# A change to a kernel

A Trainium2 kernel in raw Bass. Each change is traced through the code before it is run; then its result is given, and at the end why.

## The inputs

From the reference program:

~~~python
kernel_name = 'mk_gps_d2_gnn_r8_f0ffe3'
~~~

The reference program's inputs, by name, type and shape:

~~~text
x: float32 [3125, 512]
src: int32 [53125]
dst: int32 [53125]
edge_attr_32: float32 [53125, 32]
edge_attr_4: float32 [53125, 4]
L0_gnn_Wk: float32 [512, 512]
L0_gnn_bk: float32 [512]
L0_gnn_Wq: float32 [512, 512]
L0_gnn_bq: float32 [512]
L0_gnn_Wv: float32 [512, 512]
L0_gnn_bv: float32 [512]
L0_gnn_Wff: float32 [512, 512]
L0_gnn_bff: float32 [512]
L0_mix_qkv_w: float32 [1536, 512]
L0_mix_qkv_b: float32 [1536]
L0_mix_out_w: float32 [512, 512]
L0_mix_out_b: float32 [512]
L0_mix_ln_gamma: float32 [512]
L0_mix_ln_beta: float32 [512]
L0_ffn_Wg: float32 [512, 8]
L0_ffn_bg: float32 [8]
L0_ffn_W1: float32 [8, 512, 256]
L0_ffn_b1: float32 [8, 256]
L0_ffn_W2: float32 [8, 256, 512]
L0_ffn_b2: float32 [8, 512]
L1_gnn_W_pre0: float32 [128, 128]
L1_gnn_b_pre0: float32 [128]
L1_gnn_W_pre1: float32 [128, 128]
L1_gnn_W_nd0: float32 [128, 128]
L1_gnn_b_nd0: float32 [128]
L1_gnn_W_nd1: float32 [128, 128]
L1_gnn_W_g1: float32 [256, 256]
L1_gnn_b_g1: float32 [256]
L1_gnn_W_g2: float32 [256, 256]
L1_gnn_b_g2: float32 [256]
L1_gnn_W_f1: float32 [32, 32]
L1_gnn_W_f2: float32 [32, 512]
L1_gnn_W_s1: float32 [384, 32]
L1_gnn_W_s2: float32 [32, 512]
L1_gnn_W_o0: float32 [128, 128]
L1_gnn_b_o0: float32 [128]
L1_gnn_W_o1: float32 [128, 128]
L1_mix_W_qkv: float32 [1536, 512]
L1_mix_W_proj: float32 [512, 512]
L1_mix_b_proj: float32 [512]
L1_ffn_Wg: float32 [512, 16]
L1_ffn_bg: float32 [16]
L1_ffn_We: float32 [16, 512, 512]
L1_ffn_be: float32 [16, 512]
~~~

## The kernel

This version passes the check below. Parts that the changes do not touch are left out, as marked.

~~~python
from contextlib import ExitStack
import concourse.bass as bass
from concourse import mybir
F32 = mybir.dt.float32
I32 = mybir.dt.int32
BF16 = mybir.dt.bfloat16
F16 = mybir.dt.float16
ALU = mybir.AluOpType
ACT = mybir.ActivationFunctionType
AX = mybir.AxisListType.X
RMAX = bass.bass_isa.ReduceOp.max
P = 128
N = 3125
D = 512
NT = -(-N // P)
NP = NT * P
E = 53125
EU = 16
ET = -(-E // (P * EU)) * EU
EB = ET // EU
EH = EU // 2
U = 5
NB = NT // U
H = 8
DH = D // H
KC = D // P
ACCW = D + H
SPARE = NP
ACCR = NP + P
NACC = 2
QF = 256
NX0 = 8
NX1 = 16
XS = (2 * NP + NX0 * (P - 1)) // P
XO = -(-XS // 4) * 4
HID = 32
STATS = 7
ST = (ET * P + NT * (P - 1)) // P
SB = 20
SN = ST // SB
SQ = SB // 4
SS = SB // 2
# ... lines 43 to 48 stand in the diff
def need(eng, sem, value):
    if isinstance(value, int) and value <= 0:
        return
    eng.wait_ge(sem, value)
def last_tile(n):
    return isinstance(n, int) and n == NT - 1
def last_pass(b):
    return isinstance(b, int) and b == EB - 1
def passes(eng, count, body):
    body(0)
    if count > 2:
        with eng.Fori(1, count - 1) as i:
            body(i)
    body(count - 1)
class Stage:
    def __init__(self, nc, name):
        self.nc, self.name, self.ctx, self.sems = nc, name, ExitStack(), []
    def __enter__(self):
        self.ctx.__enter__()
        return self
    def __exit__(self, *a):
        if self.sems:
            self.nc.clear_and_free_semaphores(self.sems)
            self.nc.all_engine_barrier()
        return self.ctx.__exit__(*a)
    def sb(self, name, shape, dt=F32):
        return self.ctx.enter_context(self.nc.sbuf_tensor(f"{self.name}_{name}", shape, dt))
    def ps(self, name, shape, dt=F32):
        return self.ctx.enter_context(self.nc.psum_tensor(f"{self.name}_{name}", shape, dt))
    def sem(self, name):
        self.sems.append(self.nc.alloc_semaphore(name=f"{self.name}_{name}"))
        return self.sems[-1]
class Steps:
    def __init__(self, eng, sem, per_pass):
        self.eng, self.sem, self.per_pass, self.base, self.k = eng, sem, per_pass, 0, 0
    def begin(self, i):
        self.base, self.k = i * self.per_pass, 0
    def did(self, ins):
        self.k += 1
        ins.then_inc(self.sem, 1)
    def wait(self):
        self.eng.wait_ge(self.sem, self.base + self.k)
    def end(self):
        assert self.k == self.per_pass, (self.k, self.per_pass)
def norm_factors(vec, s_step, at, keep, tmp, eps=1e-5):
    even, odd = keep.stats[:, :, 1], keep.stats[:, :, 4]
    vec.tensor_tensor(keep.mean[:], even, odd, ALU.add).then_inc(s_step, 1)
    vec.tensor_tensor(tmp[:, 0, :], even, odd, ALU.subtract).then_inc(s_step, 1)
    vec.tensor_tensor(tmp[:, 1, :], keep.stats[:, :, 2], keep.stats[:, :, 5], ALU.add).then_inc(s_step, 1)
    vec.wait_ge(s_step, at + 3)
    vec.tensor_scalar(keep.mean[:], keep.mean[:], 0.5, None, ALU.mult).then_inc(s_step, 1)
    vec.scalar_tensor_tensor(tmp[:, 0, :], tmp[:, 0, :], 0.25, tmp[:, 0, :], ALU.mult, ALU.mult).then_inc(s_step, 1)
    vec.tensor_scalar(tmp[:, 1, :], tmp[:, 1, :], 1.0 / D, eps, ALU.mult, ALU.add).then_inc(s_step, 1)
    vec.wait_ge(s_step, at + 6)
    vec.tensor_tensor(keep.rstd[:], tmp[:, 0, :], tmp[:, 1, :], ALU.add).then_inc(s_step, 1)
    return at + STATS
def lead_rows(vec, s_t, node, count, spare, go, ints):
    vec.tensor_scalar(go[:, 0, :], count[:], 1.0, None, ALU.min).then_inc(s_t, 1)
    vec.tensor_scalar(go[:, 1, :], node[:], -1.0, spare[:], ALU.mult, ALU.add).then_inc(s_t, 1)
    vec.wait_ge(s_t, 2)
    vec.tensor_tensor(go[:, 0, :], go[:, 0, :], go[:, 1, :], ALU.mult).then_inc(s_t, 1)
    vec.wait_ge(s_t, 3)
    vec.tensor_tensor(go[:, 0, :], go[:, 0, :], node[:], ALU.add).then_inc(s_t, 1)
    vec.wait_ge(s_t, 4)
    vec.tensor_copy(ints[:], go[:, 0, :]).then_inc(s_t, 1)
def clear_sums(act, s_z, zero, acc, width):
    for rows in acc:
        rows = rows.rearrange("(p r) w -> p (r w)", p=P)
        for r in range(0, ACCR // P, 2):
            act.dma_start(rows[:, r * width:(r + 2) * width], zero[:, 0:2 * width]).then_inc(s_z, 16)
    return 16 * NACC * (ACCR // P // 2)
def load_consts(nc, io, keep):
    with Stage(nc, "consts") as s:
        ints = s.sb("ints", [P, 2, ET], I32)
        digits, lines = s.sb("digits", [P, 2, ET], I32), s.sb("lines", [P, 2, ET], BF16)
        tmp = s.sb("tmp", [P, 2, NT])
        s_c, s_i, s_f, s_w, s_st, s_v, s_r = (s.sem(n) for n in (
            "consts", "ints", "floats", "row_out", "stats", "steps", "powers"))
        s_x = [s.sem(f"x{b}") for b in range(NB)]
        with nc.Block() as block:
# ... lines 129 to 173 left out
def sort_keys(vec, s_k, s_key, s_cnt, sort, keep):
    wide = [P, NT, ET]
# ... lines 176 to 187 left out
    def rank():
        vec.wait_ge(s_k, 3)
        vec.tensor_tensor_scan(sort.rank[:].rearrange("p g t -> p (g t)"), sort.member[:].rearrange("p g t -> p (g t)"),
                               sort.zero[:].broadcast_to([P, NT * ET]), 0.0, ALU.add, ALU.add).then_inc(s_k, 1)
    def totals():
        vec.wait_ge(s_k, 4)
        vec.tensor_copy(sort.upto[:, 1:NT + 1], sort.rank[:, :, ET - 1]).then_inc(s_k, 1)
        vec.memset(sort.upto[:, 0:1], 0.0).then_inc(s_k, 1)
        vec.wait_ge(s_k, 6)
        vec.tensor_tensor(sort.total[:], sort.upto[:, 1:NT + 1], sort.upto[:, 0:NT], ALU.subtract).then_inc(s_k, 1)
    def bases(before, count):
        vec.wait_ge(s_cnt, 1)
        vec.tensor_scalar(sort.padded[:], count, P - 1.0, None, ALU.add).then_inc(s_k, 1)
        vec.tensor_tensor(sort.base[:], before, sort.upto[:, 0:NT], ALU.subtract).then_inc(s_k, 1)
        vec.wait_ge(s_k, 8)
        vec.tensor_scalar(sort.padded[:], sort.padded[:], -P, None, ALU.bitwise_and).then_inc(s_k, 1)
        vec.wait_ge(s_k, 10)
        vec.tensor_copy(sort.size[:], sort.padded[:]).then_inc(s_k, 1)
        vec.wait_ge(s_k, 11)
        vec.tensor_tensor_scan(sort.start[:], sort.size[:], sort.zero[:].broadcast_to([P, NT]), 0.0, ALU.add, ALU.add).then_inc(s_k, 1)
        vec.wait_ge(s_k, 12)
        vec.tensor_tensor(sort.start[:], sort.start[:], sort.size[:], ALU.subtract).then_inc(s_k, 1)
        vec.wait_ge(s_k, 13)
        vec.scalar_tensor_tensor(sort.base[:], sort.base[:], -1.0, sort.start[:], ALU.add, ALU.add).then_inc(s_k, 1)
    def place(c):
        cols = slice(SORT_W * c, SORT_W * (c + 1))
        at = 14 + PLACE_STEPS * c
        vec.wait_ge(s_k, at)
        vec.tensor_tensor(sort.work[:], sort.rank[:, :, cols], sort.base[:].unsqueeze(2).broadcast_to([P, NT, SORT_W]),
                          ALU.add).then_inc(s_k, 1)
        vec.wait_ge(s_k, at + 1)
        vec.tensor_tensor(sort.work[:], sort.work[:], sort.member[:, :, cols], ALU.mult).then_inc(s_k, 1)
        vec.wait_ge(s_k, at + 2)
        vec.tensor_reduce(sort.pos[:, cols], sort.work[:].rearrange("p g t -> p t g"), AX, ALU.add).then_inc(s_k, 1)
    def rows(c):
        cols = slice(SORT_W * c, SORT_W * (c + 1))
        at = 14 + PLACE_STEPS * c + 3
        vec.wait_ge(s_k, at)
        vec.tensor_copy(sort.hi[:, cols], sort.pos[:, cols]).then_inc(s_k, 1)
        vec.wait_ge(s_k, at + 1)
        vec.tensor_scalar(sort.lane[:, cols], sort.hi[:, cols], P - 1, None, ALU.bitwise_and).then_inc(s_k, 1)
        vec.tensor_scalar(sort.hi[:, cols], sort.hi[:, cols], -P, None, ALU.bitwise_and).then_inc(s_k, 1)
        vec.wait_ge(s_k, at + 3)
        vec.tensor_scalar(sort.pos[:, cols], sort.lane[:, cols], float(ST), None, ALU.mult).then_inc(s_k, 1)
        vec.wait_ge(s_k, at + 4)
        vec.scalar_tensor_tensor(sort.row[:, cols], sort.hi[:, cols], 1.0 / P, sort.pos[:, cols], ALU.mult, ALU.add).then_inc(s_k, 1)
    def owners():
        at = 14 + PLACE_STEPS * SORT_C
        vec.wait_ge(s_k, at)
        vec.tensor_scalar(sort.start[:], sort.start[:], 1.0 / P, None, ALU.mult).then_inc(s_k, 1)
        vec.wait_ge(s_k, at + 1)
        span = [1, ST, NT]
        vec.tensor_tensor(sort.reached[0:1], sort.tiles[0:1].unsqueeze(2).broadcast_to(span),
                          sort.start[0:1].unsqueeze(1).broadcast_to(span), ALU.is_ge).then_inc(s_k, 1)
        vec.wait_ge(s_k, at + 2)
        vec.tensor_reduce(sort.owner[0:1], sort.reached[0:1], AX, ALU.add).then_inc(s_k, 1)
        vec.wait_ge(s_k, at + 3)
        vec.tensor_scalar(keep.owner[0:1], sort.owner[0:1], -1.0, None, ALU.add).then_inc(s_k, 1)
    return member, rank, totals, bases, place, rows, owners
def front0(nc, io, keep):
    with Stage(nc, "f0") as s:
        sort = keep.sort
        W = s.sb("w", [P, KC, 3 * D])
        bias, bq, bkv = s.sb("bias", [P, 3, D]), s.sb("bq", [P, KC]), s.sb("bkv", [P, 2, D])
        gamma, beta = s.sb("gamma", [P, KC]), s.sb("beta", [P, KC])
        half, upper = s.sb("half", [P, 2]), s.sb("upper", [P, P])
        ones, zeros = s.sb("ones", [P, P]), s.sb("zeros", [P, D])
        xn, xh, xnT, xhT = s.sb("xn", [P, D]), s.sb("xh", [P, D]), s.sb("xnT", [P, 3, D]), s.sb("xhT", [P, 2, D])
        rows, xin = s.sb("rows", [P, 3, D]), s.sb("xin", [P, 2, D])
        y, e, v = s.sb("y", [P, 2, D]), s.sb("e", [P, 2, D]), s.sb("v", [P, D])
        loc_l = s.sb("loc_l", [ST // 4, 4, P], BF16)
        sort.row = s.sb("row", [P, ET], I32)
        sort.groups, sort.zero = s.sb("groups", [P, NT]), s.sb("zero", [P, 1])
        sort.upto, sort.total, sort.base, sort.size, sort.start = (s.sb(n, [P, NT + 1 if n == "upto" else NT]) for n in (
            "upto", "total", "base", "size", "start"))
        sort.padded = s.sb("padded", [P, NT], I32)
        tpn, tph = s.ps("tpn", [P, D]), s.ps("tph", [P, D])
        acc = [s.ps(f"acc{k}", [P, D]) for k in range(3)]
        pkv, pks, pcnt = s.ps("pkv", [P, D]), s.ps("pks", [P, D]), s.ps("pcnt", [P, D])
        s_w, s_wm = [s.sem(f"weights{k}") for k in range(3)], [s.sem(f"mixer_weights{k}") for k in range(3)]
        s_b, s_gb, s_const, s_key, s_empty = (s.sem(n) for n in ("biases", "norm_biases", "constants", "keys", "slots_empty"))
        s_xn, s_xh, s_tp, s_xT, s_xhT, s_mm, s_rows = (s.sem(n) for n in (
            "normed", "normed_twice", "transposed", "xT", "xhT", "products", "rows"))
        s_store = [s.sem(f"rows_out{w}") for w in range(3)]
        s_hstore = [s.sem(f"xhT_out{k}") for k in range(2)]
# ... lines 273 to 279 stand in the diff
        s_mix, s_y, s_e, s_el, s_v, s_kv, s_q, s_end = (s.sem(n) for n in (
            "mixer_products", "sums", "exps", "elu", "values", "kv", "q_out", "blocks"))
        STEPS = 14 + PLACE_STEPS * SORT_C + 4
        with nc.Block() as block:
            @block.sync
            def _(sp):
                sp.dma_start(sort.key[:], io["dst_sort"][:, :]).then_inc(s_key, 16)
                sp.dma_start(sort.idx[:], io["src_rows"][:, :]).then_inc(s_key, 16)
                sp.dma_start(sort.groups[:], io["groups"][:, :]).then_inc(s_key, 16)
                sp.dma_start(gamma[:], io["gamma"][:, :]).then_inc(s_gb, 16)
                sp.dma_start(beta[:], io["beta"][:, :]).then_inc(s_gb, 16)
                for k in range(3):
                    sp.dma_start(W[:, :, D * k:D * (k + 1)], io["w_att"][k].rearrange("(c p) n -> p c n", p=P)).then_inc(s_w[k], 16)
                    if k == 0:
                        sp.dma_start(bias[:], io["b_att"].rearrange("p (k n) -> p k n", k=3)).then_inc(s_bias, 16)
                sp.dma_start(io["slots"].rearrange("(p t) k -> p (t k)", p=P), io["empty"][:, :]).then_inc(s_empty, 16)
                for dst, src in ((bq[:], io["bq_mix0"][:, :]), (bkv[:], io["bkv_mix0"].rearrange("p (k n) -> p k n", k=2)),
                                 (half[:], io["half"][:, :])):
                    sp.dma_start(dst, src).then_inc(s_b, 16)
                def tables(i):
                    for j in range(U):
                        n = U * i + j
                        sp.wait_ge(s_xhT, n + 1)
                        sp.dma_start(io["xhT"][n], xhT[:, (0, 1, 0, 1, 1)[j], :]).then_inc(s_hstore[(0, 1, 0, 1, 1)[j]], 16)
                        for w in range(3):
                            sp.wait_ge(s_rows, 3 * n + w + 1)
                            sp.dma_start(io["att_rows"][w][bass.ds(n * P, P), :], rows[:, w, :]).then_inc(s_store[w], 16)
                passes(sp, NB, tables)
                for w in range(3):
                    sp.wait_ge(s_mm, 3 * (NT - 1) + w + 1)
                    sp.dma_start(W[:, :, D * w:D * (w + 1)],
                                 io["w_mix0"][:, D * w:D * (w + 1)].rearrange("(c p) n -> p c n", p=P)).then_inc(s_wm[w], 16)
                sp.wait_ge(s_hstore[0], 16 * 2 * NB)
                sp.wait_ge(s_hstore[1], 16 * 3 * NB)
                for w in range(3):
                    sp.wait_ge(s_store[w], 16 * NT)
                def node_tile(n, k):
                    need(sp, s_mix, 3 * (n - 1))
                    sp.dma_start(xin[:, k, :], io["xhT"][n]).then_inc(s_x[k], 16)
                def queries(i):
                    rows = io["att_rows"][0].rearrange("(t p) f -> p t f", p=P)[:, U * i:U * (i + 1), :]
                    sp.dma_start(keep.Q[:, U * i:U * (i + 1), :], rows).then_inc(s_q_in, 16)
                node_tile(0, 0)
                node_tile(1, 1)
                sp.wait_ge(s_k, STEPS)
                for i in range(NB):
                    queries(i)
                with sp.Fori(1, NT // 2) as i:
# ... lines 328 to 335 stand in the diff
                sp.wait_ge(s_q_in, 16 * NB)
                sp.wait_ge(s_line_out, 16)
            @block.gpsimd
            def _(pool):
                pool.dma_start(upper[:], io["upper"][:, :]).then_inc(s_up, 16)
                pool.dma_start(sort.tiles[:], io["tiles"][0:1, :]).then_inc(s_up, 16)
                pool.wait_ge(s_empty, 16)
# ... lines 343 to 351 stand in the diff
                vec.memset(ones[:], 1.0).then_inc(s_const, 1)
                vec.memset(zeros[:], 0.0).then_inc(s_const, 1)
                member, rank, totals, bases, place, placed, owners = sort_keys(vec, s_k, s_key, s_cnt0, sort, keep)
                def norms(n):
                    need(vec, s_tp, 2 * n)
                    need(vec, s_res, n)
                    vec.tensor_scalar(xn[:], keep.X[:, n, :], keep.mean[:, bass.ds(n, 1)],
                                      keep.rstd[:, bass.ds(n, 1)], ALU.subtract, ALU.mult).then_inc(s_xn, 1)
                    vec.wait_ge(s_xn, n + 1)
                    vec.tensor_scalar(xh[:], xn[:], keep.rstd2[:, bass.ds(n, 1)], None, ALU.mult).then_inc(s_xh, 1)
                    vec.tensor_tensor(keep.X[:, n, :], keep.X[:, n, :], xn[:], ALU.add).then_inc(s_res, 1)
                def order(n):
                    if n == 0:
                        member()
                    elif n == 1:
                        rank()
                    elif n == 2:
                        totals()
                    elif n == 3:
                        bases(pcnt[:, 0:NT], pcnt[:, NT:2 * NT])
                    elif n < 4 + SORT_C // 2:
                        for c in (2 * (n - 4), 2 * (n - 4) + 1):
                            place(c)
                            placed(c)
                    elif n == 4 + SORT_C // 2:
                        owners()
                norms(0)
                vec.wait_ge(s_bias, 16)
                def tables(i):
                    for j in range(U):
                        n = U * i + j
                        if not last_tile(n):
                            norms(n + 1)
                        if isinstance(n, int) and n < 2 * U:
                            order(n)
                        for w in range(3):
                            vec.wait_ge(s_mm, 3 * n + w + 1)
                            need(vec, s_store[w], 16 * n)
                            vec.tensor_tensor(rows[:, w, :], acc[w][:], bias[:, w, :], ALU.add).then_inc(s_rows, 1)
                tables(0)
                tables(1)
                with vec.Fori(2, NB - 1) as i:
                    tables(i)
                tables(NB - 1)
                vec.wait_ge(s_b, 48)
                def mix_sums(b):
                    vec.wait_ge(s_mix, 3 * b + 1)
                    need(vec, s_kv, b)
                    need(vec, s_q, 16 * b)
                    vec.tensor_tensor(y[:, 0, :].rearrange("p (c n) -> p c n", c=KC),
                                      acc[0][:].rearrange("p (c n) -> p c n", c=KC),
                                      bq[:].unsqueeze(2).broadcast_to([P, KC, P]), ALU.add).then_inc(s_y, 1)
                    vec.wait_ge(s_mix, 3 * b + 2)
                    vec.tensor_tensor(y[:, 1, :], acc[1][:], bkv[:, 0, :], ALU.add).then_inc(s_y, 1)
                def mix_values(b):
                    vec.wait_ge(s_mix, 3 * b + 3)
                    vec.tensor_tensor(v[:], acc[2][:], bkv[:, 1, :], ALU.add).then_inc(s_v, 1)
                def mix_elu(b, last):
                    vec.wait_ge(s_e, 4 * b + 2)
                    vec.scalar_tensor_tensor(y[:, 0, :], y[:, 0, :], 0.0, e[:, 0, :], ALU.max, ALU.add).then_inc(s_el, 1)
                    vec.wait_ge(s_e, 4 * b + 4)
                    ins = vec.scalar_tensor_tensor(y[:, 1, :], y[:, 1, :], 0.0, e[:, 1, :], ALU.max, ALU.add)
                    if last:
                        ins.then_inc(s_end, 1)
                        vec.wait_ge(s_end, 1)
                        ins = vec.tensor_scalar(y[:, 1, :], y[:, 1, :], keep.valid[:, NT - 1:NT], None, ALU.mult)
                    ins.then_inc(s_el, 1)
                def mix(b):
                    mix_sums(b)
                    mix_values(b)
                    mix_elu(b, isinstance(b, int) and b == NT - 1)
                passes(vec, NT, mix)
                vec.wait_ge(s_kv, NT)
                for c in range(KC):
                    vec.tensor_tensor(keep.kv[:, c, :].rearrange("p (h d) -> p h d", h=2),
                                      pkv[:, P * c:P * (c + 1)].rearrange("p (h d) -> p h d", h=2),
                                      half[:].unsqueeze(2).broadcast_to([P, 2, DH]), ALU.mult)
                vec.tensor_tensor(keep.ksum[:], pks[:, 0:KC].unsqueeze(2).broadcast_to([P, KC, 2]),
                                  half[:].unsqueeze(1).broadcast_to([P, KC, 2]), ALU.mult)
                vec.wait_ge(s_slot, 16)
# ... lines 432 to 788 left out
def leads1(nc, io, keep):
    with Stage(nc, "w1") as s:
        spare = s.sb("spare", [P, 1])
        go = s.sb("go", [P, 2, ET])
        ints = s.sb("ints", [P, ET], I32)
# ... lines 794 to 1176 left out
        tp, py = ([s.ps(f"{n}{k}", [P, D]) for k in range(2)] for n in ("tp", "py"))
# ... lines 1178 to 1637 left out
def edges1(nc, io, keep):
    with Stage(nc, "m1") as s:
# ... lines 1640 to 1644 left out
        sh = s.sb("sh", [P, ET, 4])
# ... lines 1646 to 1666 left out
        def at(b, k):
            if isinstance(b, int) and not 0 <= EU * b + k < ET:
                return None
            return b + k // EU, k % EU
        with nc.Block() as block:
# ... lines 1672 to 1690 left out
            def _(pool):
# ... lines 1692 to 1726 left out
                for r in range(R):
                    pool.wait_ge(s_add[r], 16 * (ET // R))
# ... lines 1729 to 2146 left out
        W, be = s.sb("w", [P, KC, D]), s.sb("be", [P, D])
# ... lines 2148 to 2203 left out
def program(nc, io, stop=99):
    with Stage(nc, "keep") as s:
# ... lines 2206 to 2211 left out
        keep.src = s.sb("src", [P, ET])
# ... lines 2213 to 2218 left out
        with Stage(nc, "keep0") as s0:
# ... lines 2220 to 2222 left out
            with ExitStack() as early:
                keep.sort.rec = early.enter_context(nc.sbuf_tensor("sort_rec", [P, ET, 2], I32))
                keep.sort.key, keep.sort.idx, keep.sort.hi, keep.sort.lane = (
                    early.enter_context(nc.sbuf_tensor(f"sort_{n}", [P, ET], I32)) for n in ("key", "idx", "hi", "lane"))
                keep.sort.group, keep.sort.pos = (early.enter_context(nc.sbuf_tensor(f"sort_{n}", [P, ET], F32)) for n in ("group", "pos"))
            keep.att = s0.sb("att", [P, ST, H])
            with Stage(nc, "queries") as s1:
                with ExitStack() as early:
                    keep.sort.member, keep.sort.rank = (early.enter_context(nc.sbuf_tensor(f"sort_{n}", [P, NT, ET], F16)) for n in ("member", "rank"))
                    keep.sort.work = early.enter_context(nc.sbuf_tensor("sort_work", [P, NT, SORT_W], F32))
                    keep.sort.tiles, keep.sort.owner = (early.enter_context(nc.sbuf_tensor(f"sort_{n}", [1, ST], F32)) for n in ("tiles", "owner"))
                with ExitStack() as early:
                    keep.sort.reached = early.enter_context(nc.sbuf_tensor("sort_reached", [1, ST, NT], F16))
# ... lines 2236 to 2253 left out
        with Stage(nc, "keep3") as s3:
            keep.kv, keep.ksum = s3.sb("kv", [P, KC, P]), s3.sb("ksum", [P, KC, 2])
            keep.count = s3.sb("count", [P, ET])
# ... lines 2257 to 2266 left out
def layouts(a, np):
    f = np.float32
    pad = ET * P - E
# ... lines 2270 to 2280 left out
    return {
# ... lines 2282 to 2284 left out
        "dst_sort": np.pad(a["dst"], (0, pad), constant_values=NP + P - 1).reshape(P, ET),
# ... lines 2286 to 2291 left out
        "src_rows": src_to.reshape(P, ET),
        "src_cols": src_to.reshape(ET, P).T,
# ... lines 2294 to 2331 left out
        "sh": np.pad(a["edge_attr_4"], ((0, pad), (0, 0))).reshape(ET, P, 4).transpose(1, 0, 2).reshape(P, ET * 4),
# ... lines 2333 to 2352 left out
def tensors(nc, arrays):
# ... lines 2354 to 2359 left out
    io["src_l"] = nc.dram_tensor("mid_src_l", [2, P, ET], BF16, kind="Internal").ap()
    io["loc_l"] = nc.dram_tensor("mid_loc_l", [ST, P], BF16, kind="Internal").ap()
    io["slots"] = nc.dram_tensor("mid_slots", [P * ST, 2], I32, kind="Internal").ap()
    io["lead_ix1"] = nc.dram_tensor("mid_lead_ix1", [P, ET], I32, kind="Internal").ap()
# ... lines 2364 to 2375 left out
~~~

## The check

Each version is built for the chip and then run in the instruction-level simulator with its race detector on. The run must end, and the outputs must be finite and agree with the reference within bounds. A version can fail by a data race, a semaphore race, a deadlock, NaN or inf, wrong values, a read of memory that it has not written, or a refusal by the build. The simulator fills memory that was never written with NaN and refuses most reads of bytes that still belong to an earlier tile.

## Change 1, to the kernel above

~~~diff
--- before.py
+++ after.py
@@ -43,6 +43,7 @@
 SORT_C = 8
 SORT_W = ET // SORT_C
 PLACE_STEPS = 8
+SORT_AHEAD = 16
 LEAD_STEPS = 5
 DW = 3 * P + HID
 SW = 3 * P + D
@@ -273,7 +274,7 @@
         s_bias, s_up = s.sem("table_biases"), s.sem("sort_constants")
         s_res = s.sem("residual")
         s_k, s_cnt0 = s.sem("sort_steps"), s.sem("group_counts")
-        s_put = [s.sem(f"placed{h}") for h in range(2)]
+        s_put = [s.sem(f"placed{h}") for h in range(SORT_AHEAD)]
         s_slot, s_loc, s_turn, s_line_out, s_q_in, s_loc_l = (s.sem(n) for n in (
             "slots", "locals", "locals_turned", "local_lines_out", "queries_in", "local_lines"))
         s_x = [s.sem(f"xhT_in{k}") for k in range(2)]
@@ -328,8 +329,8 @@
                     for k in range(2):
                         node_tile(2 * i + k, k)
                 node_tile(NT - 1, 0)
-                for h in range(2):
-                    sp.wait_ge(s_put[h], 16 * ET // 2)
+                for h in range(SORT_AHEAD):
+                    sp.wait_ge(s_put[h], 16 * (ET // SORT_AHEAD))
                 sp.dma_start(keep.slot[:], io["slots"].rearrange("(p t) k -> p t k", p=P)).then_inc(s_slot, 16)
                 sp.wait_ge(s_loc_l, 1)
                 sp.dma_start(io["loc_l"].rearrange("(k c) p -> c k p", k=4), loc_l[:]).then_inc(s_line_out, 16)
@@ -343,9 +344,10 @@
                 for t in range(ET):
                     if t % SORT_W == 0:
                         pool.wait_ge(s_k, 14 + PLACE_STEPS * (t // SORT_W + 1))
+                    need(pool, s_put[t % SORT_AHEAD], 16 * (t // SORT_AHEAD))
                     pool.indirect_dma_start(
                         io["slots"], bass.IndirectOffsetOnAxis(ap=sort.row[:, t:t + 1], axis=0), sort.rec[:, t, :], None,
-                    ).then_inc(s_put[t % 2], 16)
+                    ).then_inc(s_put[t % SORT_AHEAD], 16)
             @block.vector
             def _(vec):
                 vec.memset(sort.zero[:], 0.0)
~~~

### Trace

1. The hunks, in order.
 - Hunk 1 adds `SORT_AHEAD = 16`, a new module constant.
 - Hunk 2 makes `s_put` a list of 16 semaphores instead of 2.
 - Hunk 3 changes SP's final waits to 16 semaphores, each at `16 * (ET // SORT_AHEAD)`.
 - Hunk 4 adds a `need` wait on Pool ahead of each scatter and spreads the increments with `t % SORT_AHEAD`.
 - No buffer, shape, bank or address changes.

2. Constants. E = 53125 and P*EU = 2048, and ceil(53125/2048) = 26, so ET = 416. SORT_W = 416/8 = 52. ET // SORT_AHEAD = 26, with 16*26 = 416 and no remainder. NT = 25, NB = 5.

3. Does each semaphore reach the value that SP waits for? Semaphore h is incremented for t = h, h+16, ..., h+400, which is 26 scatters of 16 each, 416 in total. SP waits for `16 * (ET // SORT_AHEAD)` = 416. The old form waited for 3328 on each of two semaphores, 208 scatters each. Both forms demand exactly every scatter, so the read of `io["slots"]` into `keep.slot` still follows all 416 of them.

4. Pool's new wait by hand.
 - t = 0..15: the value is 0, an int, and `need` returns without a wait.
 - t = 16: semaphore 0 at 16, met when scatter 0 lands.
 - t = 17: semaphore 1 at 16.
 - t = 200: 200 % 16 = 8 and 200 // 16 = 12, so semaphore 8 at 192; the earlier users are t = 8, 24, ..., 184, twelve scatters, 192.
 - t = 415: semaphore 15 at 400; the earlier users are 15, ..., 399, twenty-five scatters.

 Each wait asks only for scatters already issued on this same queue.

5. Can different increments meet one wait? The Trainium skill's DMA page warns that two DMAs in flight on one semaphore can fill a count early through engine completions. Here the wait for 16*(t//16) comes immediately before the next scatter on that semaphore, so at that moment the value cannot exceed what the earlier scatters give. Only one scatter per semaphore is in flight afterwards. SP's 416 is the full total, which no partial set of increments can reach.

6. Is there a cycle among waits? Pool waits on `s_empty`, then on `s_k`, then on its own completed scatters. `s_k` comes from the Vector's `order` calls: c = 0,1 at n = 4, and so on up to c = 6,7 at n = 7, with `owners` at n = 8. Those waits concern `s_mm`, `s_store`, `s_rows` and the norm steps, never `s_put`. Each `place` makes 3 increments and each `rows` makes 5, so the threshold 14 + 8*(t//52 + 1) is reached after chunk t//52. At t = 52 the value is 30, after chunk 1; at t = 364 it is 78, after chunk 7. SP's `sp.wait_ge(s_k, STEPS)` at 82 needs `owners` only. The slower Pool delays `s_slot`, and Vector's `vec.wait_ge(s_slot, 16)` comes after its mix passes; Pool needs nothing from that point on. No loop forms in the printed code.

7. Do the added waits upset the chunk waits? At t = 52 the `s_k` wait comes first, then semaphore 4 at 48. These are two separate conditions, both satisfiable. `sort.row[:, t:t+1]` is still read only after its chunk's `rows` step has completed. The writer of `sort.rec` is among the omitted lines and its relation to the first scatter is unaltered.

8. Do scatters to `io["slots"]` overlap in a new way? Formerly no wait of the kernel limited how many could be in flight; now at most 16 can be. Concurrency only shrinks, and the fill from `io["empty"]` is still ordered by `pool.wait_ge(s_empty, 16)`.

9. Semaphore supply. The stage's visible lists add up as 3+3+5+7+3+2+2+1+2+16+6+2+8 = 60, formerly 46. The core has 256, of which some are reserved. Any semaphores of the surrounding keep stages would be in omitted lines, and the 14 extra leave a margin against the visible count. The names `placed0`..`placed15` are unique within the stage's prefix.

10. Stage exit. The clear must follow the last increment of each `s_put`. SP waits on all sixteen at their final totals inside the block. Any other user of `s_put` would be in omitted lines and cannot be judged.

11. Weighing. No fault was met. The riskiest new item is Pool's wait on its own scatter completions. It is closed by `16 * (t // SORT_AHEAD)`, which equals the increments already issued, and SP's 416 matches exactly because 416 divides by 16. The version is expected to pass.

Verdict before the run: it passes the check (chance of passing: 94 in 100).

### Result

The version passed the check. It also gave the right result on a Trainium2 chip.

## Why change 1 passed

A near version failed with a semaphore race:

~~~text
SemaphoreRace: Pool (I-542) waits for semaphore $128 f0_placed0 >= 16, which can be met by Pool (I-488) (incremented it to 16) and also by Pool (I-536) (incremented it to 144): on hardware the wait may pass after either.
~~~

From that version to this one:

~~~diff
--- before.py
+++ after.py
@@ -275,5 +275,5 @@
         s_res = s.sem("residual")
         s_k, s_cnt0 = s.sem("sort_steps"), s.sem("group_counts")
-        s_put = [s.sem(f"placed{h}") for h in range(2)]
+        s_put = [s.sem(f"placed{h}") for h in range(SORT_AHEAD)]
         s_slot, s_loc, s_turn, s_line_out, s_q_in, s_loc_l = (s.sem(n) for n in (
             "slots", "locals", "locals_turned", "local_lines_out", "queries_in", "local_lines"))
@@ -330,6 +330,6 @@
                         node_tile(2 * i + k, k)
                 node_tile(NT - 1, 0)
-                for h in range(2):
-                    sp.wait_ge(s_put[h], 16 * ET // 2)
+                for h in range(SORT_AHEAD):
+                    sp.wait_ge(s_put[h], 16 * (ET // SORT_AHEAD))
                 sp.dma_start(keep.slot[:], io["slots"].rearrange("(p t) k -> p t k", p=P)).then_inc(s_slot, 16)
                 sp.wait_ge(s_loc_l, 1)
@@ -345,8 +345,8 @@
                     if t % SORT_W == 0:
                         pool.wait_ge(s_k, 14 + PLACE_STEPS * (t // SORT_W + 1))
-                    need(pool, s_put[t % 2], 16 * (t // 2 - SORT_AHEAD // 2))
+                    need(pool, s_put[t % SORT_AHEAD], 16 * (t // SORT_AHEAD))
                     pool.indirect_dma_start(
                         io["slots"], bass.IndirectOffsetOnAxis(ap=sort.row[:, t:t + 1], axis=0), sort.rec[:, t, :], None,
-                    ).then_inc(s_put[t % 2], 16)
+                    ).then_inc(s_put[t % SORT_AHEAD], 16)
             @block.vector
             def _(vec):
~~~

The riskiest place is the new Pool wait on its own scatters. It is `need(pool, s_put[t % SORT_AHEAD], 16 * (t // SORT_AHEAD))`, and each scatter increments `s_put[t % SORT_AHEAD]`.

Before scatter t, that semaphore has had exactly t // 16 scatters issued on it. The wait therefore asks for all of them: 16 at t = 16 and 400 at t = 415. Nothing is left in flight that could meet the value early.

The near version had two semaphores and waited for `16 * (t // 2 - SORT_AHEAD // 2)`. At t = 18 that is 16 on `s_put[0]`, while nine scatters (t = 0, 2, ..., 16) could already have raised it to 144. This fits the message: I-488 "incremented it to 16" and I-536 "incremented it to 144". Likely these are the scatters t = 0 and t = 16.

The rule comes from the message, and the Trainium skill's DMA page gives the ground: engines finish independently, so completions of later DMAs on a shared semaphore can fill the count. It asks for one semaphore per in-flight slot, which sixteen semaphores provide.

SP's waits still cover every scatter, since 26 on each of 16 makes 416. The older two-semaphore kernel was safe because it waited only for the full total.

The trace in hindsight. The forecast was right. Step 5 decided it: each wait comes when every earlier scatter on its semaphore is demanded, leaving one in flight.

Step 6 is false in saying the Vector's waits concern "`s_mm`, `s_store`, `s_rows` and the norm steps". The Vector only increments `s_rows` in the printed code, and SP waits on it; `bases` also waits on `s_cnt`, passed as `s_cnt0`. The absence of a cycle is unaffected.

These counts hold on recount: 416 per semaphore, 192 at t = 200, 78 at t = 364, and 60 semaphores in the visible lists.

The result settles, for this version, the doubts of steps 7, 9 and 10 that rested on left-out lines: the writer of `sort.rec`, the semaphores of outer stages, and other users of `s_put`.

To carry over. When a throttle on in-flight DMAs is added, check that each wait asks for every increment already issued on its semaphore, save those ordered after the increments that it counts. Where a wait for an older part of the count leaves out increments that are ordered neither after the wait nor after the counted ones, use one semaphore per in-flight slot.
